# A change to a kernel

A Trainium2 kernel in raw Bass. Each change is traced through the code before it is run; then its result is given, and at the end why.

## The inputs

From the reference program:

~~~python
kernel_name = 'mk_vit_tower_cls_d2_tok_img1024_r4_7c70e9'
~~~

The reference program's inputs, by name, type and shape:

~~~text
x: float32 [32, 3, 96, 96]
cls_tok: float32 [1, 1, 256]
L0_tok_W: float32 [256, 768]
L0_tok_b: float32 [256]
L0_tok_cls_token: float32 [1, 1, 256]
L0_tok_pos_embed: float32 [1, 37, 256]
L0_attn_Wq: float32 [256, 256]
L0_attn_Wk: float32 [256, 256]
L0_attn_Wv: float32 [256, 256]
L0_attn_Wo: float32 [256, 256]
L0_ffn_w_gate: float32 [8, 256]
L0_ffn_w_in: float32 [8, 1024, 256]
L0_ffn_w_out: float32 [8, 256, 1024]
L1_attn_Wq: float32 [256, 256]
L1_attn_bq: float32 [256]
L1_attn_Wk: float32 [256, 256]
L1_attn_bk: float32 [256]
L1_attn_Wv: float32 [128, 256]
L1_attn_bv: float32 [128]
L1_attn_Wqv: float32 [512, 256]
L1_attn_bqv: float32 [512]
L1_attn_Ws: float32 [1, 48]
L1_attn_bs: float32 [1]
L1_attn_Wf: float32 [256, 256]
L1_attn_bf: float32 [256]
L1_attn_Wr1: float32 [512, 256]
L1_attn_br1: float32 [512]
L1_attn_Wr2: float32 [256, 512]
L1_attn_br2: float32 [256]
L1_attn_g1: float32 [256]
L1_attn_b1: float32 [256]
L1_attn_g2: float32 [256]
L1_attn_b2: float32 [256]
L1_ffn_W_fc: float32 [1024, 256]
L1_ffn_ln_w: float32 [1024]
L1_ffn_ln_b: float32 [1024]
L1_ffn_W_proj: float32 [256, 1024]
~~~

## The kernel

This version passes the check below. Parts that the changes do not touch are left out, as marked.

~~~python
from contextlib import ExitStack
import numpy as np
import concourse.bass as bass
from concourse import mybir
F32 = mybir.dt.float32
F32R = mybir.dt.float32r
BF16 = mybir.dt.bfloat16
ALU = mybir.AluOpType
ACT = mybir.ActivationFunctionType
AX = mybir.AxisListType.X
B, IMG, PATCH, CIN = 32, 96, 16, 3
D, H, HD, E, HID = 256, 16, 16, 8, 1024
S = (IMG // PATCH) ** 2 + 2
G = 3
R = G * S
T = -(-B // G)
LAST_SKIP = (G * T - B) * S
P = 128
NP = CIN * PATCH * PATCH // P
DC = D // P
HC = HID // P
RK = 8
QK = 32
HF = H // 2
VW = RK * HD
VE = VW + RK + 1
EPS = 1e-5
LOG_ZERO = -30000.0
MASKED = -1e30
SCALE = HD ** -0.5
CI, CH, CB, CT, CC, CS, CK, CM = np.cumsum([0, P, HF, G, E * E, HD, HD, 4]).tolist()
CW = CM + HF * S
G1, B1, G2, B2, BQ, BK, BR1, LNB, BQV, WSQ = np.cumsum([0, 2, 2, 2, 2, 2, 2, 4, HC, 4]).tolist()
VC = WSQ + 1
TOK, POS, BV, BF, BR2, WSO, BS = np.cumsum([0, D, D, VW, D, D, HD]).tolist()
RW = BS + 1
A_P, A_QKV, A_O, A_END = np.cumsum([0, NP * D, DC * 3 * D, DC * D]).tolist()
W2 = VW + RK + H
C_QK, C_V, C_G, C_F, C_R1, C_R2, C_END = np.cumsum([0, DC * 2 * D, DC * W2, DC * E, DC * D, DC * 2 * D, 4 * D]).tolist()
CHUNK = C_END // E
PV_GROUPS = [(0, 3), (3, 3), (6, 3), (9, 3), (12, 2), (14, 2)]
GS = 12
MS = 11
def constants():
# ... lines 45 to 55 left out
    c[:, CM:] = np.tile(np.where(np.arange(S)[None, :] > (p % S)[:, None], MASKED, 0.0), (1, HF))
    return c
def stand(eng, passed):
    eng.sem_inc(passed, 1)
def since(eng, sem, value):
    if not isinstance(value, int) or value > 0:
        eng.wait_ge(sem, value)
def vit_tower(nc, x_tiles, consts, vectors, rows, w_a, w_c, wqv, w_in, w_out, fc, proj, lnw, out):
    with ExitStack() as ctx:
        def sb(name, shape, dt=F32):
            return ctx.enter_context(nc.sbuf_tensor(name, shape, dt))
        def sems(names):
            return [ctx.enter_context(nc.semaphore(n)) for n in names.split()]
# ... lines 69 to 129 left out
        bk = [ctx.enter_context(nc.psum_tensor(f"bank{i}", [P, 512], F32)) for i in range(3)]
        score = ctx.enter_context(nc.psum_tensor("score", [P, 2, 512], F32))
        tb = [ctx.enter_context(nc.psum_tensor(f"tb{i}", [P, 512], F32)) for i in range(2)]
        bz = ctx.enter_context(nc.psum_tensor("bz", [P, 512], F32))
# ... lines 134 to 152 left out
        def norm_place(name, at):
            stat, rstd, normed = sems(f"{name}_stat {name}_rstd {name}_normed")
            return dict(stat=stat, rstd=rstd, normed=normed, at=small[:, at * 20:(at + 1) * 20])
        def turn_place(name):
            mm, hi, lo = sems(f"{name}_mm {name}_hi {name}_lo")
            return dict(mm=mm, hi=hi, lo=lo)
        nA, n1, n2, n3, n4 = (norm_place(f"norm{i}", i) for i in range(5))
        nD = norm_place("normD", 5)
        tA, tO, t1, t2, t3, t4, tD = (turn_place(n) for n in ("xT", "oT", "c1T", "c2T", "attT", "c3T", "dT"))
        aff2, aff4 = sems("aff2 aff4")
# ... lines 163 to 165 left out
        def _(sp):
# ... lines 167 to 174 left out
            def load_expert(e):
                sp.dma_start(ebuf[:, 0, :], w_in[e]).then_inc(expert_in, 16)
                sp.dma_start(ebuf[:, 1, :], w_out[e]).then_inc(expert_in, 16)
            def load_x(t):
                sp.wait_ge(x_split, 2 * t)
                sp.dma_start(x_raw[:], x_tiles[t]).then_inc(x_in, 16)
# ... lines 181 to 184 left out
            load_x(1)
            with sp.Fori(1, E) as t:
                load_x(t + 1)
                sp.wait_ge(combined, t)
# ... lines 189 to 192 left out
            sp.dma_start(ebuf[:, 0, :], fc).then_inc(fc_in, 16)
            sp.dma_start(ebuf[:, 1, :], proj).then_inc(fc_in, 16)
            sp.wait_ge(s_mm, 2 * T)
            sp.dma_start(lnwt[0:R], lnw).then_inc(lnw_in, 16)
            with sp.Fori(0, T - 1) as t:
                sp.wait_ge(done, t + 1)
                sp.dma_start(out[bass.ds(t * R, R), :], h[0:R, t, :]).then_inc(stored, 16)
            sp.wait_ge(done, T)
            sp.dma_start(out[B * S - (R - LAST_SKIP):B * S, :], h[LAST_SKIP:R, T - 1, :]).then_inc(stored, 16)
            sp.wait_ge(stored, 16 * T)
        @block.gpsimd
        def _(gp):
            gp.memset(half[:], -0.5).then_inc(init, 1)
            gp.memset(ones[:], 1.0).then_inc(init, 1)
            gp.memset(q_exp[:], 0.0).then_inc(init, 1)
            gp.memset(v0[:], 1.0).then_inc(init, 1)
            gp.memset(v1[:], 1.0).then_inc(init, 1)
            def split_x(t):
                gp.wait_ge(x_in, 16 * (t + 1))
                since(gp, patch_mm, t)
                stand(gp, gp_passed)
                gp.tensor_copy(xs[:, 0, :], x_raw[:]).then_inc(x_split, 1)
                gp.wait_ge(x_split, 2 * t + 1)
                gp.tensor_tensor(xs[:, 1, :], x_raw[:], xs[:, 0, :].bitcast(F32), ALU.subtract).then_inc(x_split, 1)
            def rstd(n, t, sem=None):
                gp.wait_ge(n["stat"], 3 * t + 3)
                gp.tensor_tensor(n["at"][0:R, 9:10], n["at"][0:R, 8:9], half[0:R], ALU.pow).then_inc(n["rstd"], 1)
            def a_step(t, split=True):
                rstd(nA, t)
                if split:
                    split_x(t + 1)
                gp.wait_ge(roped_parts, 3 * t + 3)
                since(gp, qkT_mm, t)
                gp.tensor_tensor(rq[0:R], rc[0:R], rs[0:R], ALU.add).then_inc(roped, 1)
            split_x(0)
            a_step(0)
            gp.wait_ge(wc_in, 16)
            gp.wait_ge(prep, 5)
            with gp.Fori(1, E + 1) as t:
                a_step(t)
                part = bass.ds((t - 1) * CHUNK, CHUNK)
                gp.tensor_copy(wc[:, 0, part], raw[:, part]).then_inc(wc_split, 1)
                gp.wait_ge(wc_split, 2 * t - 1)
                gp.tensor_tensor(wc[:, 1, part], raw[:, part], wc[:, 0, part].bitcast(F32), ALU.subtract).then_inc(wc_split, 1)
            a_step(E + 1)
            a_step(E + 2, False)
            def c1(t):
                rstd(n1, t)
            def c2(t):
                rstd(n2, t)
                gp.wait_ge(n2["normed"], t + 1)
                gp.tensor_tensor(x1b[0:R, t, :], x1[0:R], row[0:R, BF:BF + D], ALU.add).then_inc(x1_kept, 1)
                rstd(n3, t)
            def c3(t):
                rstd(n4, t)
                gp.wait_ge(n4["normed"], t + 1)
                gp.tensor_tensor(r2[0:R], r2[0:R], row[0:R, BR2:BR2 + D], ALU.add).then_inc(h_r2, 1)
                gp.wait_ge(h_r2, 2 * t + 1)
                gp.tensor_tensor(h[0:R, t, :], h[0:R, t, :], r2[0:R], ALU.add).then_inc(h_r2, 1)
            c1(0)
            c2(0)
            c1(1)
            with gp.Fori(2, T) as t:
                c2(t - 1)
                c1(t)
                c3(t - 2)
            c2(T - 1)
            c3(T - 2)
            c3(T - 1)
            def d2(t):
                gp.wait_ge(g_stat, 4 * t + 4)
                gp.tensor_tensor(th[0:R, 7:8], th[0:R, 6:7], half[0:R], ALU.pow).then_inc(g_rstd, 1)
                gp.wait_ge(nD["normed"], t + 1)
                gp.tensor_tensor(h[0:R, t, :], h[0:R, t, :], bw[0:R], ALU.add).then_inc(hb_ready, 1)
            rstd(nD, 0)
            gp.wait_ge(bw_ready, 1)
            with gp.Fori(1, T) as t:
                rstd(nD, t)
                d2(t - 1)
            d2(T - 1)
        @block.scalar
        def _(act):
            for i, (a, b, s) in enumerate(((A_P, A_QKV, wp_in), (A_QKV, A_O, wqkv_in), (A_O, A_END, wo_in))):
                act.wait_ge(s, 16)
                act.activation(wa[:, 0, a:b], raw[:, a:b], ACT.Copy).then_inc(wa_hi, 1)
            def turn_hi(tp, xh, src, t, free=None):
                act.wait_ge(tp["mm"], t + 1)
                if free:
                    since(act, *free)
                act.activation(xh[:], src, ACT.Copy).then_inc(tp["hi"], 1)
            def two(x):
                return x.rearrange("p (c r) -> p c r", c=DC)
            def affine_hi(tp, aff, xh, t, free):
                act.wait_ge(aff, 2 * t + 2)
                since(act, *free)
                act.activation(xh[:], y2[:], ACT.Copy).then_inc(tp["hi"], 1)
            def a1_x(t):
                turn_hi(tA, xth[0], two(bk[0][:, 256:256 + 2 * R]), t, (qkv_mm, t))
            def a1_v(t):
                act.wait_ge(qkv_mm, t + 1)
                since(act, pv0_mm, t)
                act.activation(v0[0:R, :, 0:HD], bk[2][0:R, 0:D].rearrange("p (h d) -> p h d", h=H),
                               ACT.Copy).then_inc(v0_ready, 1)
            def a1_q(t):
                act.wait_ge(qkT_mm, t + 1)
                since(act, s_mm, t)
                for f in range(2):
                    act.activation(qd(f),
                                   bk[2][:, f * R:(f + 1) * R].rearrange("p (b s) -> p b s", b=G),
                                   ACT.Copy).then_inc(q_ready, 1)
            def qd(f):
                return q_exp[:, f, :, 0:S]
            def softmax_exp(n):
                act.wait_ge(shifted, 2 * n + 2)
                since(act, pt_mm, 4 * n)
                for b in range(G):
                    act.activation(p_exp[0:R, :, b * S:(b + 1) * S], sc[0:R], ACT.Exp,
                                   bias=cst[0:R, CB + b:CB + b + 1], scale=SCALE).then_inc(exps, 1)
            def pt_out(n, free):
                for g in (0, 2):
                    act.wait_ge(pt_mm, 4 * n + g + 1)
                    if g == 0:
                        since(act, *free)
                    act.activation(pt[0:R, 4 * g:4 * g + 4, :], tb[0][0:R, 0:4 * R].rearrange("p (h r) -> p h r", h=4),
                                   ACT.Copy).then_inc(pt_act, 1)
            def a2_o(t):
                turn_hi(tO, xth[1], two(bk2(1)[:, 0:2 * R]), t, (wo_mm, t))
            def expert_hi(e):
                act.wait_ge(combined, e + 1)
                act.activation(we_h[:, :, e, :], bz[:].rearrange("p (m n) -> p m n", m=DC), ACT.Copy).then_inc(we_hi, 1)
            act.wait_ge(init, 5)
            act.wait_ge(cst_in, 16)
            act.wait_ge(vec_in, 16)
            a1_x(0)
            a1_v(0)
            a1_q(0)
            def a_step(t, expert):
                softmax_exp(t - 1)
                pt_out(t - 1, (pv0_mm, t - 1))
                a1_x(t)
                a1_v(t)
                a2_o(t - 1)
                if expert:
                    expert_hi(t - 1)
                a1_q(t)
            with act.Fori(1, E + 1) as t:
                a_step(t, True)
            a_step(E + 1, False)
            a_step(E + 2, False)
            softmax_exp(T - 1)
            pt_out(T - 1, (pv0_mm, T - 1))
            a2_o(T - 1)
            def c1_x(t):
                turn_hi(t1, xth[0], two(bk[0][:, 0:2 * R]), t, (moe_mm, 4 * t))
            def c1_gate(t):
                act.wait_ge(gate_step, GS * t + 3)
                act.activation(gl[0:R, 3, :], gl[0:R, 2, :], ACT.Exp).then_inc(gate_exp, 1)
            def c2_x(t):
                affine_hi(t2, aff2, xth[1], t, (kv1_mm, t))
            def c2_q(t):
                act.wait_ge(q1_mm, t + 1)
                for f in range(2):
                    act.activation(qd(f), tb[0][:, f * R:(f + 1) * R].rearrange("p (b s) -> p b s", b=G),
                                   ACT.Identity, bias=vec[:, BQ + f:BQ + f + 1]).then_inc(q_ready, 1)
            def c2_pt(t):
                if isinstance(t, int) and t == 0:
                    pt_out(T, (pv0_mm, T))
                else:
                    pt_out(t + T, (pv1_mm, 6 * t))
            def c2_pv(t):
                for g, (h0, k) in enumerate(PV_GROUPS):
                    act.wait_ge(pv1_mm, 6 * t + g + 1)
                    if g == 0:
                        since(act, mix_step, MS * t)
                    act.activation(o1[0:R, h0:h0 + k, :],
                                   score[0:R, g % 2, 0:k * VE].rearrange("p (h d) -> p h d", h=k), ACT.Copy).then_inc(pv1_out, 1)
            def c2_mix(t):
                act.wait_ge(mix_step, MS * t + 5)
                act.activation(mx[0:R, 1, :], mx[0:R, 0, :], ACT.Exp).then_inc(mix_exp, 1)
            def c3_att(t):
                turn_hi(t3, xth[2], two(bz[:, 0:2 * R]), t, (wr1_mm, t))
            def c3_x(t):
                affine_hi(t4, aff4, xth[2], t, (wf_mm, t + 1))
            def c3_relu(t):
                act.wait_ge(relu_32, 4 * t + 4)
                since(act, wr2_mm, t)
                act.activation(rh[:], r32.rearrange("p (j r) -> p j r", j=4), ACT.Copy).then_inc(relu_hi, 1)
            def c_step(t, one, two_, three):
                if two_:
                    c2_x(t - 1)
                if one:
                    c1_x(t)
                if three:
                    c3_att(t - 2)
                if two_:
                    c2_q(t - 1)
                if one:
                    c1_gate(t)
                if two_:
                    softmax_exp(t - 1 + T)
                if three:
                    c3_x(t - 2)
                if two_:
                    c2_pt(t - 1)
                if three:
                    c3_relu(t - 2)
                if two_:
                    c2_pv(t - 1)
                    c2_mix(t - 1)
            c_step(0, True, False, False)
            c_step(1, True, True, False)
            with act.Fori(2, T) as t:
                c_step(t, True, True, True)
            c_step(T, False, True, True)
            c_step(T + 1, False, False, True)
            def d1(t):
                turn_hi(tD, xth[0], two(bk[0][:, 0:2 * R]), t, (fc_mm, 2 * t))
            def d1_gelu(t):
                for q in range(2):
                    act.wait_ge(fc_mm, 2 * t + q + 1)
                    if q == 0:
                        since(act, gw_ready, t)
                    act.activation(gel[0:R, q * 512:(q + 1) * 512], bk[1 + q][0:R, :], ACT.Gelu).then_inc(gelu, 1)
            def d2_hi(t):
                for q in range(2):
                    act.wait_ge(gT_mm, 2 * t + q + 1)
                    if q == 0:
                        since(act, proj_mm, t)
                    act.activation(gth[:, 4 * q:4 * q + 4, :], score[:, q, 0:4 * R].rearrange("p (c r) -> p c r", c=4),
                                   ACT.Copy).then_inc(gT_hi, 1)
            d1(0)
            d1_gelu(0)
            with act.Fori(1, T) as t:
                d1(t)
                d2_hi(t - 1)
                d1_gelu(t)
            d2_hi(T - 1)
        @block.vector
        def _(dve):
            V = nc.vector
            def norm(n, src, dst, t, free=None):
                a = n["at"][0:R]
                stand(dve, dve_passed)
                V.bn_stats(a[:, 0:6], src).then_inc(n["stat"], 1)
                dve.wait_ge(n["stat"], 3 * t + 1)
                stand(dve, dve_passed)
                V.bn_aggr(a[:, 6:8], a[:, 0:6]).then_inc(n["stat"], 1)
                dve.wait_ge(n["stat"], 3 * t + 2)
                V.tensor_scalar(a[:, 8:9], a[:, 7:8], EPS, None, ALU.add).then_inc(n["stat"], 1)
                dve.wait_ge(n["rstd"], t + 1)
                if free:
                    since(dve, *free)
                V.tensor_scalar(dst, src, a[:, 6:7], a[:, 9:10], ALU.subtract, ALU.mult).then_inc(n["normed"], 1)
            def two(x):
                return x.rearrange("p (c r) -> p c r", c=DC)
            def turn_lo(tp, xh, xl, src, t):
                dve.wait_ge(tp["hi"], t + 1)
                V.tensor_tensor(xl[:], src, xh[:].bitcast(F32), ALU.subtract).then_inc(tp["lo"], 1)
            def affine_lo(tp, aff, xh, xl, src, g, b, t):
                dve.wait_ge(tp["mm"], t + 1)
                since(dve, tp["lo"], t)
                for c in range(DC):
                    V.tensor_scalar(y2[:, c, :], src[:, c, :], vec[:, g + c:g + c + 1], vec[:, b + c:b + c + 1],
                                    ALU.mult, ALU.add).then_inc(aff, 1)
                dve.wait_ge(aff, 2 * t + 2)
                dve.wait_ge(tp["hi"], t + 1)
                V.tensor_tensor(xl[:], y2[:], xh[:].bitcast(F32), ALU.subtract).then_inc(tp["lo"], 1)
            dve.wait_ge(init, 5)
            dve.wait_ge(row_in, 16)
            V.tensor_tensor(row[0:R, TOK:TOK + D], row[0:R, TOK:TOK + D], row[0:R, POS:POS + D], ALU.add).then_inc(table, 1)
            for i, (a, b) in enumerate(((A_P, A_QKV), (A_QKV, A_O), (A_O, A_END))):
# ... lines 464 to 468 left out
            def a1_embed(t):
                dve.wait_ge(patch_mm, t + 1)
                V.tensor_tensor(h[0:R, t, :], bk[0][0:R, 0:D], row[0:R, TOK:TOK + D], ALU.add).then_inc(embedded, 1)
                dve.wait_ge(embedded, t + 1)
                norm(nA, h[0:R, t, :], xn[0:R], t, (tA["mm"], t))
            def a1_x(t):
                turn_lo(tA, xth[0], xtl[0], two(bk[0][:, 256:256 + 2 * R]), t)
# ... lines 476 to 486 left out
            def a1_k(t):
                dve.wait_ge(qkT_mm, t + 1)
                since(dve, s_mm, t)
                for f in range(2):
                    kT = bk[1][:, f * R:(1 + f) * R].unsqueeze(1).broadcast_to([P, HF, R])
                    V.tensor_tensor(k_exp[:, f], kT, hmask, ALU.mult).then_inc(k_ready, 1)
# ... lines 493 to 502 left out
            def pt_out(n, free):
                for g in (1, 3):
                    dve.wait_ge(pt_mm, 4 * n + g + 1)
                    if g == 1:
                        since(dve, *free)
                    V.tensor_copy(pt[0:R, 4 * g:4 * g + 4, :],
                                  tb[1][0:R, 0:4 * R].rearrange("p (h r) -> p h r", h=4)).then_inc(pt_dve, 1)
            def a2_o(t):
                dve.wait_ge(pv0_mm, t + 1)
                o = score[0:R, 0, 0:H * (HD + 1)].rearrange("p (h d) -> p h d", h=H)
                V.reciprocal(rinv0[0:R], o[:, :, HD]).then_inc(rinv0_ready, 1)
                dve.wait_ge(rinv0_ready, t + 1)
                since(dve, tO["mm"], t)
                V.tensor_tensor(att[0:R].rearrange("p (h d) -> p h d", h=H), o[:, :, 0:HD],
                                rinv0[0:R].unsqueeze(2).broadcast_to([R, H, HD]), ALU.mult).then_inc(o_ready, 1)
            def a2_lo(t):
                turn_lo(tO, xth[1], xtl[1], two(bk2(1)[:, 0:2 * R]), t)
            def a2_res(t):
                dve.wait_ge(wo_mm, t + 1)
                V.tensor_tensor(h[0:R, t, :], bk2(1)[0:R, 256:512], h[0:R, t, :], ALU.add).then_inc(res0, 1)
            def expert_lo(e):
                dve.wait_ge(we_hi, e + 1)
                V.tensor_tensor(we_l[:, :, e, :], bz[:].rearrange("p (m n) -> p m n", m=DC),
                                we_h[:, :, e, :].bitcast(F32), ALU.subtract).then_inc(we_lo, 1)
# ... lines 527 to 531 left out
            dve.wait_ge(vec_in, 16)
            wv = raw[:, C_V:C_G].rearrange("p (c n) -> p c n", c=DC)
            tmp = p_exp[:].rearrange("p h r -> p (h r)")
            wso = row[:, WSO:WSO + HD].unsqueeze(1)
            for c in range(DC):
                V.tensor_tensor(tmp[:, c * VW:(c + 1) * VW].rearrange("p (r d) -> p r d", r=RK),
                                wv[:, c, 0:VW].rearrange("p (r d) -> p r d", r=RK), wso.broadcast_to([P, RK, HD]),
                                ALU.mult).then_inc(table, 1)
            V.tensor_tensor(tmp[:, 2 * VW:3 * VW].rearrange("p (r d) -> p r d", r=RK),
                            row[:, BV:BV + VW].rearrange("p (r d) -> p r d", r=RK), wso.broadcast_to([P, RK, HD]),
                            ALU.mult).then_inc(table, 1)
            dve.wait_ge(table, 6)
            V.tensor_reduce(wv[:, :, VW:VW + RK], tmp[:, 0:2 * VW].rearrange("p (c r d) -> p c r d", c=DC, r=RK),
                            AX, ALU.add).then_inc(prep, 1)
            V.tensor_reduce(vtab[:, VW:VW + RK], tmp[:, 2 * VW:3 * VW].rearrange("p (r d) -> p r d", r=RK),
                            AX, ALU.add).then_inc(prep, 1)
            V.tensor_copy(vtab[:, 0:VW], row[:, BV:BV + VW]).then_inc(prep, 1)
            bl = tmp[:, 3 * VW:3 * VW + 4]
            V.tensor_scalar(bl, cst[:, CK:CK + 4], vec[:, WSQ:WSQ + 1], float(QK) ** -0.5, ALU.mult, ALU.mult).then_inc(table, 1)
            dve.wait_ge(table, 7)
            for c in range(4):
                V.tensor_scalar(tmp[:, 3 * VW + 4 + 4 * c:3 * VW + 8 + 4 * c], bl, vec[:, BQV + c:BQV + c + 1], None,
                                ALU.mult).then_inc(table, 1)
            dve.wait_ge(prep_mm, 1)
            V.tensor_copy(wv[:, :, VW + RK:W2], bz[:, 0:2 * H].rearrange("p (c h) -> p c h", c=DC)).then_inc(prep, 1)
            V.tensor_scalar(cb[:], bz[:, 2 * H:3 * H], row[:, BS:BS + 1], None, ALU.add).then_inc(prep, 1)
            def a_step(t, expert):
                softmax_shift(t - 1)
                a1_embed(t)
                pt_out(t - 1, (pv0_mm, t - 1))
                a1_x(t)
                a2_o(t - 1)
                a1_rope(t)
                a2_lo(t - 1)
                if expert:
                    expert_lo(t - 1)
                a2_res(t - 1)
                a1_k(t)
            with dve.Fori(1, E + 1) as t:
                a_step(t, True)
            a_step(E + 1, False)
            a_step(E + 2, False)
            softmax_shift(T - 1)
            pt_out(T - 1, (pv0_mm, T - 1))
            a2_o(T - 1)
            a2_lo(T - 1)
            a2_res(T - 1)
            def c1_norm(t):
                dve.wait_ge(res0, t + 1)
                norm(n1, h[0:R, t, :], xn[0:R], t, (t1["mm"], t) if not isinstance(t, int) or t else (tA["mm"], T))
            def c1_x(t):
                turn_lo(t1, xth[0], xtl[0], two(bk[0][:, 0:2 * R]), t)
            def c1_gates(t):
                k = [GS * t]
                def step(ins):
                    k[0] = k[0] + 1
                    ins.then_inc(gate_step, 1)
                    dve.wait_ge(gate_step, k[0])
                g = gl[0:R]
                dve.wait_ge(gate_mm, t + 1)
                step(V.tensor_copy(g[:, 0, :], bk[0][0:R, 256:256 + E]))
                step(V.tensor_reduce(g[:, 1, 0:1], g[:, 0, :], AX, ALU.max))
                step(V.tensor_scalar(g[:, 2, :], g[:, 0, :], g[:, 1, 0:1], None, ALU.subtract))
                mine = g[:, 0, :].unsqueeze(2).broadcast_to([R, E, E])
                other = g[:, 0, :].unsqueeze(1).broadcast_to([R, E, E])
                before = cst[0:R, CT:CT + E * E].rearrange("p (a b) -> p a b", a=E)
                step(V.tensor_tensor(g8[0:R, 0], other, mine, ALU.is_gt))
                step(V.tensor_tensor(g8[0:R, 1], other, mine, ALU.is_equal))
                step(V.tensor_tensor(g8[0:R, 1], g8[0:R, 1], before, ALU.mult))
                step(V.tensor_tensor(g8[0:R, 0], g8[0:R, 0], g8[0:R, 1], ALU.add))
                step(V.tensor_reduce(g[:, 4, :], g8[0:R, 0], AX, ALU.add))
                dve.wait_ge(gate_exp, t + 1)
                step(V.scalar_tensor_tensor(g[:, 5, :], g[:, 4, :], 1.5, g[:, 3, :], ALU.is_lt, ALU.mult))
                step(V.tensor_reduce(g[:, 6, 0:1], g[:, 5, :], AX, ALU.add))
                step(V.reciprocal(g[:, 6, 1:2], g[:, 6, 0:1]))
                step(V.tensor_scalar(g[:, 7, :], g[:, 5, :], g[:, 6, 1:2], None, ALU.mult))
            def c1_acc(t, pairs):
                for p in pairs:
                    dve.wait_ge(moe_mm, 4 * t + p + 1)
                    for i in range(2):
                        e = 2 * p + i
                        since(dve, moe_acc, 8 * t + e)
                        V.scalar_tensor_tensor(h[0:R, t, :], bk[1 + p % 2][0:R, i * D:(i + 1) * D],
                                               gl[0:R, 7, e:e + 1], h[0:R, t, :], ALU.mult, ALU.add).then_inc(moe_acc, 1)
            def c2_norms(t):
                dve.wait_ge(moe_acc, 8 * t + 8)
                since(dve, x1_kept, t)
                norm(n2, h[0:R, t, :], x1[0:R], t)
                dve.wait_ge(n2["normed"], t + 1)
                norm(n3, x1[0:R], x2[0:R], t, (t2["mm"], t))
            def c2_x(t):
                affine_lo(t2, aff2, xth[1], xtl[1], two(tb[0][:, 0:2 * R]), G1, B1, t)
            def c2_k(t):
                dve.wait_ge(kv1_mm, t + 1)
                for f in range(2):
                    kT = tb[1][:, f * R:(1 + f) * R].unsqueeze(1).broadcast_to([P, HF, R])
                    V.scalar_tensor_tensor(k_exp[:, f], kT, vec[:, BK + f:BK + f + 1], hmask,
                                           ALU.add, ALU.mult).then_inc(k_ready, 1)
            def c2_v(t):
                since(dve, pv1_mm, 6 * t)
                since(dve, mix_step, MS * t)
                V.tensor_tensor(v1[0:R, 0:VE - 1], tb[1][0:R, 2 * R:2 * R + VE - 1], vtab[0:R], ALU.add).then_inc(v1_ready, 1)
                V.tensor_tensor(qvs[0:R], tb[1][0:R, 2 * R + VE - 1:2 * R + W2], cb[0:R], ALU.add).then_inc(v1_ready, 1)
            def c2_pt(t):
                if isinstance(t, int) and t == 0:
                    pt_out(T, (pv0_mm, T))
                else:
                    pt_out(t + T, (pv1_mm, 6 * t))
            def c2_mix(t):
                k = [MS * t]
                def step(ins):
                    k[0] = k[0] + 1
                    ins.then_inc(mix_step, 1)
                    dve.wait_ge(mix_step, k[0])
                def over(x):
                    return x.unsqueeze(2).broadcast_to([R, H, RK])
                c = mx[0:R, 0].rearrange("p (h r) -> p h r", h=H)
                ex = mx[0:R, 1].rearrange("p (h r) -> p h r", h=H)
                w = mx[0:R, 2].rearrange("p (h r) -> p h r", h=H)
                m = [mr[0:R, i] for i in range(3)]
                dve.wait_ge(pv1_out, 6 * t + 6)
                step(V.reciprocal(m[0], o1[0:R, :, VE - 1]))
                step(V.tensor_tensor(c, o1[0:R, :, VW:VW + RK], over(m[0]), ALU.mult))
                step(V.tensor_tensor(c, c, over(qvs[0:R]), ALU.add))
                step(V.tensor_reduce(m[1], c, AX, ALU.max))
                step(V.tensor_tensor(c, c, over(m[1]), ALU.subtract))
                dve.wait_ge(mix_exp, t + 1)
                step(V.tensor_reduce(m[1], ex, AX, ALU.add))
                step(V.reciprocal(m[2], m[1]))
                step(V.tensor_tensor(m[2], m[2], m[0], ALU.mult))
                step(V.tensor_tensor(w, ex, over(m[2]), ALU.mult))
                o = o1[0:R, :, 0:VW].rearrange("p h (r d) -> p h r d", r=RK)
                step(V.tensor_tensor(o, o, w.unsqueeze(3).broadcast_to([R, H, RK, HD]), ALU.mult))
                since(dve, t3["mm"], t)
                if isinstance(t, int) and t == 0:
                    dve.wait_ge(tO["mm"], T)
                step(V.tensor_reduce(att[0:R].rearrange("p (h d) -> p h d", h=H), o.rearrange("p h r d -> p h d r"), AX, ALU.add))
            def c3_att(t):
                turn_lo(t3, xth[2], xtl[2], two(bz[:, 0:2 * R]), t)
            def c3_r2(t):
                dve.wait_ge(wf_mm, t + 1)
                dve.wait_ge(x1_kept, t + 1)
                since(dve, h_r2, 2 * t)
                V.tensor_tensor(r2[0:R], bz[0:R, 256:512], x1b[0:R, t, :], ALU.add).then_inc(r2_ready, 1)
                dve.wait_ge(r2_ready, t + 1)
                norm(n4, r2[0:R], x3[0:R], t, (t4["mm"], t))
            def c3_x(t):
                affine_lo(t4, aff4, xth[2], xtl[2], two(bz[:, 0:2 * R]), G2, B2, t)
            def c3_relu(t):
                dve.wait_ge(wr1_mm, t + 1)
                for j in range(4):
                    V.tensor_scalar(r32[:, j * R:(j + 1) * R], bz[:, j * R:(j + 1) * R], vec[:, BR1 + j:BR1 + j + 1], 0.0,
                                    ALU.add, ALU.max).then_inc(relu_32, 1)
                dve.wait_ge(relu_32, 4 * t + 4)
                dve.wait_ge(relu_hi, t + 1)
                V.tensor_tensor(rl[:], r32.rearrange("p (j r) -> p j r", j=4), rh[:].bitcast(F32), ALU.subtract).then_inc(relu_lo, 1)
            def c3_res(t):
                dve.wait_ge(wr2_mm, t + 1)
                dve.wait_ge(h_r2, 2 * t + 2)
                V.tensor_tensor(h[0:R, t, :], bz[0:R, 0:D], h[0:R, t, :], ALU.add).then_inc(res1, 1)
            def c_step(t, one, two_, three):
                if two_:
                    c2_norms(t - 1)
                if one:
                    c1_norm(t)
                if two_:
                    c2_x(t - 1)
                if one:
                    c1_x(t)
                if three:
                    c3_att(t - 2)
                if two_:
                    c2_k(t - 1)
                    c2_v(t - 1)
                if one:
                    c1_gates(t)
                if two_:
                    softmax_shift(t - 1 + T)
                if three:
                    c3_r2(t - 2)
                if one:
                    c1_acc(t, (0, 1))
                if three:
                    c3_x(t - 2)
                if two_:
                    c2_pt(t - 1)
                if three:
                    c3_relu(t - 2)
                if one:
                    c1_acc(t, (2, 3))
                if three:
                    c3_res(t - 2)
                if two_:
                    c2_mix(t - 1)
            c_step(0, True, False, False)
            dve.wait_ge(fc_in, 32)
            for i in range(2):
                V.tensor_reduce(th[:, i:i + 1], ebuf[:, i, :], AX, ALU.add, apply_absolute_value=True).then_inc(tern, 1)
            dve.wait_ge(tern_mm, 1)
            V.tensor_scalar(th[:, 2:4], tb[0][:, 0:2], 0.5 / (D * HID), 0.5e-6, ALU.mult, ALU.add).then_inc(tern, 1)
            dve.wait_ge(tern, 3)
            V.tensor_scalar(th[:, 4:6], th[:, 2:4], -1.0, None, ALU.mult).then_inc(tern, 1)
            dve.wait_ge(tern, 4)
            dve.wait_ge(wo_mm, T)
            for i in range(2):
                V.tensor_scalar(wa[:, i, 0:HC * D], ebuf[:, i, :], th[:, 4 + i:5 + i], None, ALU.is_lt).then_inc(tern, 1)
            dve.wait_ge(tern, 6)
            for i in range(2):
                V.scalar_tensor_tensor(wa[:, i, 0:HC * D], ebuf[:, i, :], th[:, 2 + i:3 + i],
                                       wa[:, i, 0:HC * D].bitcast(F32), ALU.is_gt, ALU.subtract).then_inc(tern, 1)
            c_step(1, True, True, False)
            with dve.Fori(2, T) as t:
                c_step(t, True, True, True)
            c_step(T, False, True, True)
            c_step(T + 1, False, False, True)
            def d1_norm(t):
                dve.wait_ge(res1, t + 1)
                norm(nD, h[0:R, t, :], xn[0:R], t, (tD["mm"], t) if not isinstance(t, int) or t else (t1["mm"], T))
            def d1_x(t):
                turn_lo(tD, xth[0], xtl[0], two(bk[0][:, 0:2 * R]), t)
            def d2_norm(t):
                st = mx[0:R, 0, 0:12]
                for q in range(2):
                    dve.wait_ge(gelu, 2 * t + q + 1)
                    V.bn_stats(st[:, 6 * q:6 * q + 6], gel[0:R, q * 512:(q + 1) * 512]).then_inc(g_stat, 1)
                dve.wait_ge(g_stat, 4 * t + 2)
                stand(dve, dve_passed)
                V.bn_aggr(mr[0:R, 0, 0:2], st).then_inc(g_stat, 1)
                dve.wait_ge(g_stat, 4 * t + 3)
                since(dve, done, t)
                V.tensor_scalar(th[0:R, 6:7], mr[0:R, 0, 1:2], EPS, None, ALU.add).then_inc(g_stat, 1)
                since(dve, gT_mm, 2 * t)
                V.scalar_tensor_tensor(gw[0:R], gel[0:R], mr[0:R, 0, 0:1], lnwt[0:R], ALU.subtract, ALU.mult).then_inc(gw_ready, 1)
            def d2_lo(t):
                for q in range(2):
                    dve.wait_ge(gT_hi, 2 * t + q + 1)
                    V.tensor_tensor(gtl[:, 4 * q:4 * q + 4, :], score[:, q, 0:4 * R].rearrange("p (c r) -> p c r", c=4),
                                    gth[:, 4 * q:4 * q + 4, :].bitcast(F32), ALU.subtract).then_inc(gT_lo, 1)
            def d2_out(t):
                dve.wait_ge(proj_mm, t + 1)
                dve.wait_ge(hb_ready, t + 1)
                dve.wait_ge(g_rstd, t + 1)
                V.scalar_tensor_tensor(h[0:R, t, :], tb[0][0:R, 0:D], th[0:R, 7:8], h[0:R, t, :],
                                       ALU.mult, ALU.add).then_inc(done, 1)
            dve.wait_ge(pv1_mm, 6 * T)
            V.tensor_copy(pt[:, 0:HC, :], vec[:, LNB:LNB + HC].unsqueeze(2).broadcast_to([P, HC, R])).then_inc(tern, 1)
            dve.wait_ge(tern_mm, 2)
            V.tensor_copy(bw[0:R], tb[1][0:R, 0:D]).then_inc(bw_ready, 1)
            d1_norm(0)
            d1_x(0)
            dve.wait_ge(lnw_in, 16)
            with dve.Fori(1, T) as t:
                d1_norm(t)
                d2_norm(t - 1)
                d1_x(t)
                d2_lo(t - 1)
                d2_out(t - 1)
            d2_norm(T - 1)
            d2_lo(T - 1)
            d2_out(T - 1)
        @block.tensor
        def _(pe):
            def mm3(dst, lh, ll, rh_, rl_, first, last):
                pe.matmul(dst, lh, rh_, start=first, stop=False)
                pe.matmul(dst, lh, rl_, start=False, stop=False)
                return pe.matmul(dst, ll, rh_, start=False, stop=last)
            def product(dst, xh, xl, w, at, width, cols):
                a, b = cols
                for c in range(DC):
                    o = at + c * width
                    last = mm3(dst, xh[:, c, :], xl[:, c, :], w[:, 0, o + a:o + b], w[:, 1, o + a:o + b], c == 0, c == DC - 1)
                return last
            def turned(dst, x):
                for c in range(DC):
                    last = pe.transpose(dst[:, c * R:(c + 1) * R], x[0:R, c * P:(c + 1) * P], cst[0:R, CI:CI + R])
                return last
            def turn(tp, dst, x, ready, t):
                pe.wait_ge(ready, t + 1)
                turned(dst, x).then_inc(tp["mm"], 1)
            def a1_patch(t):
                pe.wait_ge(x_split, 2 * t + 2)
                since(pe, tA["lo"], t)
                for c in range(NP):
                    last = mm3(bk[0][0:R, 0:D], xs[:, 0, c * R:(c + 1) * R], xs[:, 1, c * R:(c + 1) * R],
                               wa[:, 0, A_P + c * D:A_P + (c + 1) * D], wa[:, 1, A_P + c * D:A_P + (c + 1) * D],
                               c == 0, c == NP - 1)
                last.then_inc(patch_mm, 1)
            def a1_x(t):
                turn(tA, bk[0][:, 256:256 + 2 * R], xn, nA["normed"], t)
            def a1_qkv(t):
                pe.wait_ge(tA["lo"], t + 1)
                since(pe, k_ready, 2 * t)
                since(pe, q_ready, 2 * t)
                product(bk[1][0:R, :], xth[0], xtl[0], wa, A_QKV, 3 * D, (0, 2 * D))
                product(bk[2][0:R, 0:D], xth[0], xtl[0], wa, A_QKV, 3 * D, (2 * D, 3 * D)).then_inc(qkv_mm, 1)
            def a1_qkT(t):
                pe.wait_ge(roped, t + 1)
                pe.wait_ge(v0_ready, t + 1)
                turned(bk[2][:, 0:2 * R], rq[:, 0:D])
                turned(bk[1][:, 0:2 * R], rq[:, D:2 * D]).then_inc(qkT_mm, 1)
            def scores(n, causal):
                pe.wait_ge(q_ready, 2 * n + 2)
                pe.wait_ge(k_ready, 2 * n + 2)
                for f in range(2):
                    dst = score[0:R, f, 0:HF * S]
                    if causal:
                        pe.matmul(dst, idb[0:R, 0:R], cmask[0:R], start=True, stop=False)
                    for b in range(G):
                        last = pe.matmul(dst, q_exp[:, f].rearrange("p b x -> p (b x)")[:, b * R:(b + 1) * R],
# ... lines 841 to 852 left out
            def a2_pv(t):
                pe.wait_ge(pt_act, 2 * t + 2)
                pe.wait_ge(pt_dve, 2 * t + 2)
                pe.wait_ge(v0_ready, t + 1)
                for i in range(H):
                    last = pe.matmul(score[0:R, 0, i * (HD + 1):(i + 1) * (HD + 1)], pt[0:R, i, :], v0[0:R, i, :],
                                     start=True, stop=True)
                last.then_inc(pv0_mm, 1)
            def a2_o(t):
                turn(tO, bk2(1)[:, 0:2 * R], att, o_ready, t)
            def a2_wo(t):
                pe.wait_ge(tO["lo"], t + 1)
                product(bk2(1)[0:R, 256:512], xth[1], xtl[1], wa, A_O, D, (0, D)).then_inc(wo_mm, 1)
            def combine(e, m):
                if m == 0:
                    pe.wait_ge(expert_in, 32 * e + 32)
                    since(pe, we_lo, e)
                for c in range(HC):
                    last = pe.matmul(bz[:, m * D:(m + 1) * D], ebuf[:, 0, c * D + m * P:c * D + (m + 1) * P],
                                     ebuf[:, 1, c * D:(c + 1) * D], start=(c == 0), stop=(c == HC - 1))
                if m == DC - 1:
                    last.then_inc(combined, 1)
            pe.wait_ge(wa_lo, 3)
            pe.wait_ge(cst_in, 16)
            pe.wait_ge(table, 3)
            pe.wait_ge(init, 5)
            a1_patch(0)
            a1_x(0)
            a1_qkv(0)
            a1_qkT(0)
            pe.wait_ge(wqv_in, 16)
            pe.wait_ge(table, 11)
            tmp = p_exp[:].rearrange("p h r -> p (h r)")
            for c in range(4):
                for m in range(DC):
                    pe.matmul(bz[:, m * H + 4 * c:m * H + 4 * c + 4], ptf[:, c * D + m * P:c * D + (m + 1) * P],
                              tmp[:, 3 * VW:3 * VW + 4], start=True, stop=True)
                last = pe.matmul(bz[:, 2 * H + 4 * c:2 * H + 4 * c + 4], ones[:],
                                 tmp[:, 3 * VW + 4 + 4 * c:3 * VW + 8 + 4 * c], start=True, stop=True)
            last.then_inc(prep_mm, 1)
            pe.wait_ge(prep, 5)
            def a_step(t, expert):
                scores(t - 1, True)
                a1_patch(t)
                if expert:
                    combine(t - 1, 0)
                turn_p(t - 1)
                a1_x(t)
                a2_pv(t - 1)
                a1_qkv(t)
                a2_o(t - 1)
                if expert:
                    combine(t - 1, 1)
                a2_wo(t - 1)
                a1_qkT(t)
            with pe.Fori(1, E + 1) as t:
                a_step(t, True)
            a_step(E + 1, False)
            a_step(E + 2, False)
            scores(T - 1, True)
            turn_p(T - 1)
            a2_pv(T - 1)
            a2_o(T - 1)
            a2_wo(T - 1)
            def c1_x(t):
                turn(t1, bk[0][:, 0:2 * R], xn, n1["normed"], t)
            def c1_gate(t):
                pe.wait_ge(t1["lo"], t + 1)
                product(bk[0][0:R, 256:256 + E], xth[0], xtl[0], wc, C_G, E, (0, E)).then_inc(gate_mm, 1)
            def c1_moe(t, pairs):
                for p in pairs:
                    if p >= 2:
                        pe.wait_ge(moe_acc, 8 * t + 2 * (p - 1))
                    for c in range(DC):
                        last = mm3(bk[1 + p % 2][0:R, :], xth[0][:, c, :], xtl[0][:, c, :],
                                   we_h[:, c, 2 * p:2 * p + 2, :].rearrange("p e d -> p (e d)"),
                                   we_l[:, c, 2 * p:2 * p + 2, :].rearrange("p e d -> p (e d)"), c == 0, c == DC - 1)
                    last.then_inc(moe_mm, 1)
            def c2_x(t):
                since(pe, pt_act, 2 * (t + T))
                since(pe, pt_dve, 2 * (t + T))
                turn(t2, tb[0][:, 0:2 * R], x2, n3["normed"], t)
            def c2_qkv(t):
                pe.wait_ge(t2["lo"], t + 1)
                for j in range(4):
                    for c in range(DC):
                        o = C_QK + c * 2 * D + j * P
                        last = mm3(tb[j // 2][:, j % 2 * R:(j % 2 + 1) * R], wc[:, 0, o:o + P], wc[:, 1, o:o + P],
                                   xth[1][:, c, :], xtl[1][:, c, :], c == 0, c == DC - 1)
                    if j == 1:
                        last.then_inc(q1_mm, 1)
                product(tb[1][0:R, 2 * R:2 * R + W2], xth[1], xtl[1], wc, C_V, W2, (0, W2)).then_inc(kv1_mm, 1)
            def c2_pv(t):
                pe.wait_ge(pt_act, 2 * (t + T) + 2)
                pe.wait_ge(pt_dve, 2 * (t + T) + 2)
                pe.wait_ge(v1_ready, 2 * t + 2)
                for g, (h0, k) in enumerate(PV_GROUPS):
                    if g >= 2:
                        pe.wait_ge(pv1_out, 6 * t + g - 1)
                    for i in range(k):
                        last = pe.matmul(score[0:R, g % 2, i * VE:(i + 1) * VE], pt[0:R, h0 + i, :], v1[0:R, :],
                                         start=True, stop=True)
                    last.then_inc(pv1_mm, 1)
            def c3_att(t):
                since(pe, res1, t)
                pe.wait_ge(mix_step, MS * t + MS)
                turned(bz[:, 0:2 * R], att).then_inc(t3["mm"], 1)
            def c3_wf(t):
                pe.wait_ge(t3["lo"], t + 1)
                product(bz[0:R, 256:512], xth[2], xtl[2], wc, C_F, D, (0, D)).then_inc(wf_mm, 1)
            def c3_x(t):
                turn(t4, bz[:, 0:2 * R], x3, n4["normed"], t)
# ... lines 965 to 972 left out
            def c3_r2(t):
                pe.wait_ge(relu_lo, t + 1)
                for j in range(4):
                    o = C_R2 + j * D
                    last = mm3(bz[0:R, 0:D], rh[:, j, :], rl[:, j, :], wc[:, 0, o:o + D], wc[:, 1, o:o + D], j == 0, j == 3)
                last.then_inc(wr2_mm, 1)
            def c_step(t, one, two_, three):
                if two_:
                    c2_x(t - 1)
                if one:
                    c1_x(t)
                if three:
                    c3_att(t - 2)
                if two_:
                    c2_qkv(t - 1)
                if one:
                    c1_gate(t)
                if three:
                    c3_wf(t - 2)
                if one:
                    c1_moe(t, (0,))
                if two_:
                    scores(t - 1 + T, False)
                if one:
                    c1_moe(t, (1,))
                if three:
                    c3_x(t - 2)
                if three:
                    c3_r1(t - 2)
                if two_:
                    turn_p(t - 1 + T)
                if one:
                    c1_moe(t, (2, 3))
                if three:
                    c3_r2(t - 2)
                if two_:
                    c2_pv(t - 1)
            pe.wait_ge(wc_split, 2 * E)
            c_step(0, True, False, False)
            pe.wait_ge(tern, 2)
            pe.wait_ge(pt_act, 2 * T)
            pe.matmul(tb[0][:, 0:2], ones[:], th[:, 0:2], start=True, stop=True).then_inc(tern_mm, 1)
            pe.wait_ge(tern, 3)
            c_step(1, True, True, False)
            with pe.Fori(2, T) as t:
                c_step(t, True, True, True)
            c_step(T, False, True, True)
            c_step(T + 1, False, False, True)
            pe.wait_ge(tern, 9)
            for c in range(HC):
                last = pe.matmul(tb[1][0:R, 0:D], pt[:, c, :], projt[:, c, :].bitcast(F32), start=(c == 0), stop=(c == HC - 1))
            last.then_inc(tern_mm, 1)
            def d1_x(t):
                turn(tD, bk[0][:, 0:2 * R], xn, nD["normed"], t)
            def d1_fc(t):
                pe.wait_ge(tD["lo"], t + 1)
                since(pe, gelu, 2 * t)
                for q in range(2):
                    for c in range(DC):
                        w = fct[:, c, q * 512:(q + 1) * 512]
                        pe.matmul(bk[1 + q][0:R, :], xth[0][:, c, :], w, start=(c == 0), stop=False)
                        last = pe.matmul(bk[1 + q][0:R, :], xtl[0][:, c, :], w, start=False, stop=(c == DC - 1))
                    last.then_inc(fc_mm, 1)
            def d2_turn(t):
                pe.wait_ge(gw_ready, t + 1)
                since(pe, gT_lo, 2 * t)
                for q in range(2):
                    for c in range(4):
                        k = 4 * q + c
                        last = pe.transpose(score[:, q, c * R:(c + 1) * R], gw[0:R, k * P:(k + 1) * P], cst[0:R, CI:CI + R])
                    last.then_inc(gT_mm, 1)
            def d2_proj(t):
                pe.wait_ge(gT_lo, 2 * t + 2)
                since(pe, done, t)
                for c in range(HC):
                    pe.matmul(tb[0][0:R, 0:D], gth[:, c, :], projt[:, c, :], start=(c == 0), stop=False)
                    last = pe.matmul(tb[0][0:R, 0:D], gtl[:, c, :], projt[:, c, :], start=False, stop=(c == HC - 1))
                last.then_inc(proj_mm, 1)
            d1_x(0)
            d1_fc(0)
            with pe.Fori(1, T) as t:
                d1_x(t)
                d2_turn(t - 1)
                d1_fc(t)
                d2_proj(t - 1)
            d2_turn(T - 1)
            d2_proj(T - 1)
def lay_out(i):
    f = np.float32
    a = {k: np.asarray(v) for k, v in i.items()}
    n = IMG // PATCH
    def chunks(w, c):
        return w.reshape(c, P, -1).transpose(1, 0, 2).reshape(P, -1)
    def column(v, c):
        return v.reshape(c, P).T
    x = a["x"].reshape(B, CIN, n, PATCH, n, PATCH).transpose(1, 3, 5, 0, 2, 4).reshape(NP, P, B, n * n)
    xt = np.zeros((T, P, NP, G, S), f)
    for t in range(T):
        b0 = min(G * t, B - G)
        xt[t, :, :, :, 2:] = x[:, :, b0:b0 + G].transpose(1, 0, 2, 3)
    rows = np.zeros((P, RW), f)
    tok = np.concatenate([a["cls_tok"].reshape(1, D), a["L0_tok_cls_token"].reshape(1, D),
                          np.broadcast_to(a["L0_tok_b"], (S - 2, D))], 0)
    pos = np.concatenate([np.zeros((1, D), f), a["L0_tok_pos_embed"].reshape(S - 1, D)], 0)
    rows[:R, TOK:TOK + D] = np.tile(tok, (G, 1))
    rows[:R, POS:POS + D] = np.tile(pos, (G, 1))
    ws = a["L1_attn_Ws"].reshape(-1)
    for at, v in ((BV, a["L1_attn_bv"]), (BF, a["L1_attn_bf"]), (BR2, a["L1_attn_br2"]), (WSO, ws[QK:]), (BS, a["L1_attn_bs"])):
        rows[:, at:at + v.size] = v
    vectors = np.concatenate(
        [column(a["L1_attn_g1"], 2), column(a["L1_attn_b1"], 2), column(a["L1_attn_g2"], 2), column(a["L1_attn_b2"], 2),
         column(a["L1_attn_bq"], 2), column(a["L1_attn_bk"], 2), column(a["L1_attn_br1"], 4), column(a["L1_ffn_ln_b"], HC),
         column(a["L1_attn_bqv"], 4), np.tile(ws[:QK], 4)[:, None]], 1)
    w_a = np.concatenate(
        [chunks(a["L0_tok_W"].T, NP), chunks(np.concatenate([a["L0_attn_Wq"].T, a["L0_attn_Wk"].T, a["L0_attn_Wv"].T], 1), DC),
         chunks(a["L0_attn_Wo"].T, DC)], 1)
    wv = np.concatenate([a["L1_attn_Wv"].T, np.zeros((D, W2 - VW), f)], 1)
    w_c = np.concatenate(
        [chunks(np.concatenate([a["L1_attn_Wq"].T, a["L1_attn_Wk"].T], 1), DC), chunks(wv, DC), chunks(a["L0_ffn_w_gate"].T, DC),
# ... lines 1092 to 1099 left out
def kernel(**inputs):
    import concourse.bacc as bacc
    from concourse.bass_utils import run_bass_kernel_spmd as run
    nc = bacc.Bacc("TRN2", target_bir_lowering=False, num_devices=1)
    arrays = {f"in_{k}": np.ascontiguousarray(v) for k, v in lay_out(inputs).items()}
    args = [nc.dram_tensor(k, v.shape, mybir.dt.from_np(v.dtype), kind="ExternalInput").ap() for k, v in arrays.items()]
    out = nc.dram_tensor("out_0", (B * S, D), F32, kind="ExternalOutput").ap()
# ... lines 1107 to 1110 left out
~~~

## The check

Each version is built for the chip and then run in the instruction-level simulator with its race detector on. The run must end, and the outputs must be finite and agree with the reference within bounds. A version can fail by a data race, a semaphore race, a deadlock, NaN or inf, wrong values, a read of memory that it has not written, or a refusal by the build. The simulator fills memory that was never written with NaN and refuses most reads of bytes that still belong to an earlier tile. The race detector takes semaphore waits and drains, with what follows from them, as order. Queue order serves between TensorE's matmuls and transposes, except in the row-tile case below; on another engine it does not order a compute instruction's write after an earlier compute instruction's read, whatever the distance. It also counts as data races, when nothing orders them, two engines on one PSUM bank and 32-partition quadrant, reads included; two matmuls from different row tiles of one tiling mode into one bank and quadrant; and two Pool instructions in which different Q7 cores both read or both write the same 16 partitions, the cores being counted from each operand's start partition. A wait on an engine's compute instruction covers its earlier compute instructions. Most reads of SBUF or PSUM bytes last written under another tensor's name are refused, padding included.

## Change 1, to the kernel above

~~~diff
--- before.py
+++ after.py
@@ -228,12 +228,15 @@
             a_step(0)
             gp.wait_ge(wc_in, 16)
             gp.wait_ge(prep, 5)
-            with gp.Fori(1, E + 1) as t:
+            def a_step_wc(t):
                 a_step(t)
                 part = bass.ds((t - 1) * CHUNK, CHUNK)
                 gp.tensor_copy(wc[:, 0, part], raw[:, part]).then_inc(wc_split, 1)
                 gp.wait_ge(wc_split, 2 * t - 1)
                 gp.tensor_tensor(wc[:, 1, part], raw[:, part], wc[:, 0, part].bitcast(F32), ALU.subtract).then_inc(wc_split, 1)
+            a_step_wc(1)
+            with gp.Fori(2, E + 1) as t:
+                a_step_wc(t)
             a_step(E + 1)
             a_step(E + 2, False)
             def c1(t):
@@ -252,7 +255,10 @@
             c1(0)
             c2(0)
             c1(1)
-            with gp.Fori(2, T) as t:
+            c2(1)
+            c1(2)
+            c3(0)
+            with gp.Fori(3, T) as t:
                 c2(t - 1)
                 c1(t)
                 c3(t - 2)
@@ -266,7 +272,9 @@
                 gp.tensor_tensor(h[0:R, t, :], h[0:R, t, :], bw[0:R], ALU.add).then_inc(hb_ready, 1)
             rstd(nD, 0)
             gp.wait_ge(bw_ready, 1)
-            with gp.Fori(1, T) as t:
+            rstd(nD, t)
+            d2(0)
+            with gp.Fori(2, T) as t:
                 rstd(nD, t)
                 d2(t - 1)
             d2(T - 1)
@@ -335,7 +343,8 @@
                 if expert:
                     expert_hi(t - 1)
                 a1_q(t)
-            with act.Fori(1, E + 1) as t:
+            a_step(1, True)
+            with act.Fori(2, E + 1) as t:
                 a_step(t, True)
             a_step(E + 1, False)
             a_step(E + 2, False)
@@ -401,7 +410,8 @@
                     c2_mix(t - 1)
             c_step(0, True, False, False)
             c_step(1, True, True, False)
-            with act.Fori(2, T) as t:
+            c_step(2, True, True, True)
+            with act.Fori(3, T) as t:
                 c_step(t, True, True, True)
             c_step(T, False, True, True)
             c_step(T + 1, False, False, True)
@@ -422,7 +432,10 @@
                                    ACT.Copy).then_inc(gT_hi, 1)
             d1(0)
             d1_gelu(0)
-            with act.Fori(1, T) as t:
+            d1(1)
+            d2_hi(0)
+            d1_gelu(1)
+            with act.Fori(2, T) as t:
                 d1(t)
                 d2_hi(t - 1)
                 d1_gelu(t)
@@ -567,7 +580,8 @@
                     expert_lo(t - 1)
                 a2_res(t - 1)
                 a1_k(t)
-            with dve.Fori(1, E + 1) as t:
+            a_step(1, True)
+            with dve.Fori(2, E + 1) as t:
                 a_step(t, True)
             a_step(E + 1, False)
             a_step(E + 2, False)
@@ -740,7 +754,8 @@
                 V.scalar_tensor_tensor(wa[:, i, 0:HC * D], ebuf[:, i, :], th[:, 2 + i:3 + i],
                                        wa[:, i, 0:HC * D].bitcast(F32), ALU.is_gt, ALU.subtract).then_inc(tern, 1)
             c_step(1, True, True, False)
-            with dve.Fori(2, T) as t:
+            c_step(2, True, True, True)
+            with dve.Fori(3, T) as t:
                 c_step(t, True, True, True)
             c_step(T, False, True, True)
             c_step(T + 1, False, False, True)
@@ -780,7 +795,12 @@
             d1_norm(0)
             d1_x(0)
             dve.wait_ge(lnw_in, 16)
-            with dve.Fori(1, T) as t:
+            d1_norm(1)
+            d2_norm(0)
+            d1_x(1)
+            d2_lo(0)
+            d2_out(0)
+            with dve.Fori(2, T) as t:
                 d1_norm(t)
                 d2_norm(t - 1)
                 d1_x(t)
@@ -905,7 +925,8 @@
                     combine(t - 1, 1)
                 a2_wo(t - 1)
                 a1_qkT(t)
-            with pe.Fori(1, E + 1) as t:
+            a_step(1, True)
+            with pe.Fori(2, E + 1) as t:
                 a_step(t, True)
             a_step(E + 1, False)
             a_step(E + 2, False)
@@ -1014,7 +1035,8 @@
             pe.matmul(tb[0][:, 0:2], ones[:], th[:, 0:2], start=True, stop=True).then_inc(tern_mm, 1)
             pe.wait_ge(tern, 3)
             c_step(1, True, True, False)
-            with pe.Fori(2, T) as t:
+            c_step(2, True, True, True)
+            with pe.Fori(3, T) as t:
                 c_step(t, True, True, True)
             c_step(T, False, True, True)
             c_step(T + 1, False, False, True)
@@ -1050,7 +1072,11 @@
                 last.then_inc(proj_mm, 1)
             d1_x(0)
             d1_fc(0)
-            with pe.Fori(1, T) as t:
+            d1_x(1)
+            d2_turn(0)
+            d1_fc(1)
+            d2_proj(0)
+            with pe.Fori(2, T) as t:
                 d1_x(t)
                 d2_turn(t - 1)
                 d1_fc(t)
~~~

### Trace

**Step 1: the diff, hunk by hunk.**
- Pool, phase A: body moved into `a_step_wc(t)`, called with 1, then `Fori(2, E + 1)`. Touches `raw`, `wc`, `wc_split`, nA, `x_split`, `roped`.
- Pool, phase C: `c2(1)`, `c1(2)`, `c3(0)` peeled, then `Fori(3, T)`. Touches n1 to n4, `x1b`, `r2`, `h`, `h_r2`.
- Pool, phase D: `rstd(nD, t)` and `d2(0)` before `Fori(2, T)`. Touches nD's stat and rstd, `th`, `h`, `hb_ready`.
- Activation: `a_step(1, True)`; `c_step(2, ...)`; `d1(1)`, `d2_hi(0)`, `d1_gelu(1)`.
- Vector: `a_step(1, True)`; `c_step(2, ...)`; `d1_norm(1)`, `d2_norm(0)`, `d1_x(1)`, `d2_lo(0)`, `d2_out(0)`.
- Tensor: `a_step(1, True)`; `c_step(2, ...)`; `d1_x(1)`, `d2_turn(0)`, `d1_fc(1)`, `d2_proj(0)`.

No buffer, bank or semaphore is added.

**Step 2: sizes.** S = 6*6 + 2 = 38, R = 114, T = ceil(32/3) = 11, E = 8. Phase A trips were 1..8 and are now 1 plus 2..8. Phase C trips were 2..10 and are now 2 plus 3..10. Phase D trips were 1..10 and are now 1 plus 2..10. Every trip number is still covered once, provided each peeled call receives the right number.

**Step 3: Pool, phase A.** `a_step_wc(1)` runs `a_step(1)`. It waits nA stat >= 6, splits x for tile 2 with `x_in` >= 48, and waits `x_split` >= 5 between hi and lo. Then `part = bass.ds((t - 1) * CHUNK, CHUNK)` is `ds(0, CHUNK)`, and the wait `wc_split` >= 2*1 - 1 = 1 matches the copy's increment. Trip 2 waits 3 and trip 8 waits 15. The total is 16, which Tensor's `pe.wait_ge(wc_split, 2 * E)` needs. The order of Pool work is the same as before. This closes on those counts.

**Step 4: phase A elsewhere, trip 1 as an integer.** Do any free waits vanish that were needed? `since` skips only an integer value of 0 or less. In Activation, `pt_out(0, (pv0_mm, 0))` skips a wait for 0, which always holds. `a1_x(1)` keeps `qkv_mm` >= 1, and `expert_hi(0)` waits `combined` >= 1. In Tensor, `combine(0, 0)` waits `expert_in` >= 32, and `since(pe, we_lo, 0)` is vacuous. In Vector, `expert_lo(0)` waits `we_hi` >= 1. Indexing `we_h[:, :, e, :]` with e = 0 drops the dimension as `h[0:R, t, :]` with an integer already does, leaving [P, DC, D] against bz's view. `a1_rope`, `scores`, `turn_p` and `softmax_shift` are partly left out, so nothing is claimed of their inner lines.

**Step 5: phase C, trip 2.** The integer tests are the likely snag in peeling. `c2_pt` is called with t - 1 = 1. `isinstance(t, int) and t == 0` is false, so the else branch waits `pv1_mm` >= 6. `c2_mix(1)` takes `t3["mm"]` >= 1 and not the tO branch. `c1_norm(2)` picks `(t1["mm"], 2)`, since t is nonzero. These are the values the loop gave at t = 2. `c1_gates(2)` starts at 24 and ends at 36; `c2_mix(1)` runs from 11 to 22. Pool's peeled order `c2(1)`, `c1(2)`, `c3(0)` is the loop body at t = 2. `c3(0)` waits n4 stat >= 3, and `h_r2` >= 1 between its two operations. The last trip, t = 10, still gives `c2(9)`, `c1(10)`, `c3(8)`, followed by `c2(10)`, `c3(9)`, `c3(10)`. Phase C closes.

**Step 6: phase D on Activation, Vector and Tensor.** Vector calls `d1_norm(1)`, which uses `(tD["mm"], 1)`, then `d2_norm(0)`, `d1_x(1)`, `d2_lo(0)`, `d2_out(0)`. That is the loop body at t = 1 with literals. Tensor calls `d1_x(1)`, `d2_turn(0)`, `d1_fc(1)`, `d2_proj(0)`, and Activation calls `d1(1)`, `d2_hi(0)`, `d1_gelu(1)`. All three match.

**Step 7: phase D on Pool.** The peeled lines read:

`rstd(nD, 0)` / `gp.wait_ge(bw_ready, 1)` / `rstd(nD, t)` / `d2(0)` / `with gp.Fori(2, T) as t:`

Which t is this? The other peeled calls use literals, while this one stands before the `with` that binds t for phase D. The latest binding in the Pool function is `with gp.Fori(3, T) as t:` of phase C; parameters of the nested functions are separate names. Python therefore raises no NameError, and t is the counter of the finished loop over 3..10. After that loop a counter holds 11 if it was advanced before the exit test, or 10 if it was not. No printed Pool loop stands between to change it.

**Step 8: what that wait needs.** `rstd` does `gp.wait_ge(n["stat"], 3 * t + 3)`. With t = 11 this is 36; with t = 10 it is 33. Only `norm(nD, ...)` on Vector increments nD's stat, three per tile, so all 11 tiles give 33. A wait for 36 can never be met. A wait for 33 needs Vector to finish the statistics of tile 10.

**Step 9: how far can Vector go?** `d1_norm(0)` raises stat to 3, Pool's `rstd(nD, 0)` gives rstd = 1, and the tile is normalised. `bw_ready` comes from Vector before that, so Pool gets past its wait. Vector then runs `d1_norm(1)`: stat reaches 6, then `dve.wait_ge(n["rstd"], t + 1)` asks rstd >= 2. The second rstd increment lies behind Pool's wait for 33 or 36. Vector stays at stat 6, and Pool stays too.

**Step 10: can another engine break it?** Tensor's `d1_x(1)` waits nD normed >= 2, which follows Vector's stuck wait. Activation's `d1(1)` waits tD mm >= 2, which follows Tensor. Sync waits `done` >= 1, which comes from `d2_out(0)`, behind `d1_norm(1)` on Vector. None of them increments nD's stat or rstd, so the cycle is closed under either counter value.

**Step 11: other outcomes.** Could the builder reject a loop value used outside its loop? The Trainium skill does not say, and no printed line shows such a check, so a refusal remains a smaller possibility. A pass would need the old counter to read 1, or at least a value with 3*t + 3 <= 6, which a loop from 3 does not leave. No race comes earlier in the peeled trips, because their waits and order are those of the loop.

**Step 12: weighing.** The peeling of phases A and C and of three engines in phase D keeps the trips. The one fault is `rstd(nD, t)` on Pool, where tile 1 is meant and the exhausted phase C counter is used. It is met on every schedule: Pool waits for 33 or 36 at stat 6, while Vector waits for rstd 2. The forecast is a hang at the start of phase D, with a build refusal over the stale loop value as the lesser alternative.

Verdict before the run: it deadlocks (chance of passing: 3 in 100).

### Result

The version deadlocked.

~~~text
DeadlockException: Deadlock detected!
simulate(): machine quiescent with 28 timeline(s) still parked — deadlock:
  core 0 I-1968: parked on SemWait { wait: SyncWait { sync_type: semaphore, id: 197, ant_name: Some("normD_rstd"), wait_mode: sem_ge_imm, wait_value: Some(2), wait_reg: None }, receive_overhead_ns: 11 }
  core 0 I-338: parked on SemWait { wait: SyncWait { sync_type: semaphore, id: 196, ant_name: Some("normD_stat"), wait_mode: sem_ge_reg, wait_value: None, wait_reg: Some("Pool_tmp_335") }, receive_overhead_ns: 35 }
  core 0 I-3463: parked on SemWait { wait: SyncWait { sync_type: semaphore, id: 198, ant_name: Some("normD_normed"), wait_mode: sem_ge_imm, wait_value: Some(2), wait_reg: None }, receive_overhead_ns: 29 }
[cut]
~~~

## Trying a fix

Step 7 found this fault. Vector's I-1968 is parked on `normD_rstd` for 2, and Tensor's `d1_x(1)` wait fits I-3463 on `normD_normed` for 2. I-338 on `normD_stat` compares with register `Pool_tmp_335`, which shows the peeled `rstd(nD, t)` took a loop counter where the literal 1 belongs.

~~~diff
--- before.py
+++ after.py
@@ -273,5 +273,5 @@
             rstd(nD, 0)
             gp.wait_ge(bw_ready, 1)
-            rstd(nD, t)
+            rstd(nD, 1)
             d2(0)
             with gp.Fori(2, T) as t:
~~~

With the literal, Pool waits for stat 6, which `d1_norm(1)` supplies, and its increment gives Vector the rstd of 2. Then `d2(0)` and trips 2 to 10 cover tiles 0 to 9, and `d2(T - 1)` the last, so the counts equal those of the passing kernel. The hang hid phase D's later peeled lines and loops, but their order and waits match the old bodies. A second fault is a small risk. Chance of passing: 95 in 100.

The patched version passed the check.

The run confirms that the literal ends the deadlock and that the other peeled trips pass with it; no hunk was tested alone, and the patched version was not run on a chip. The patch cures the fault: Pool again waits for tile 1's statistics, with no order added. It gives up neither an overlap nor a part of the change. The printed code shows no other place to mend.

## Why change 1 failed

The rule is Python's: a name used before a `with ... as t:` line keeps its last binding in that function. Before the change, `rstd(nD, t)` stood only inside `with gp.Fori(1, T) as t:`, which gave it 1 on the first trip. The peeled copy lost that binding, and `since` played no part, as `rstd` waits directly.

A chip would hang too (not run). The Trainium skill's page on debugging hangs names unsatisfiable semaphore waits as a usual cause, and nothing here rests on a checker rule.

The trace in hindsight. The verdict before the run was right, and the patched version passed. Steps 7 to 9 decided it, and they hold in binding `t` to the finished counter and in stopping Vector short of tile 1's rstd.

The value 10 or 11 in step 7 was an assumption about how the loop leaves its counter. No run prints the value, so which one it was stays open; step 10 had closed the circle under either. The first result settles step 11's doubt: the build accepted a loop value used outside its loop. Step 4 set aside `a1_rope`, `scores`, `turn_p` and `softmax_shift` as partly left out; the verdict did not rest on them, and the passing run includes their peeled trips.

To carry over. When the first trip of a loop is peeled by copying its body, check that every use of the loop variable in the copy takes that trip's number, as a literal or through a binding made before it. Where an earlier loop used the same name, Python raises no error, and a semaphore wait can take that loop's stale counter.
